# A change to a kernel

A Trainium2 kernel in raw Bass. Each change is traced through the code before it is run; then its result is given, and at the end why.

## The inputs

From the reference program:

~~~python
kernel_name = 'mk_gnn_resnorm_d1_gnn_r64_4ea468'
_drawn_inputs = setup_inputs
def setup_inputs(seed: int=0):
    np.random.seed(seed)
    _w = jnp.asarray
    def _rec_inputs():
        import jax
        import jax.numpy as jnp
        _gk = jax.random.key(seed)
        x = -8.776e-05 + 1 * jax.random.normal(jax.random.fold_in(_gk, 1), (100000, 256), jnp.float32)
        src = jax.random.randint(jax.random.fold_in(_gk, 2), (25000,), 0, 100000, jnp.int32)
        dst = jax.random.randint(jax.random.fold_in(_gk, 3), (25000,), 0, 100000, jnp.int32)
        _o = jnp.argsort(dst, stable=True)
        src = src[_o]
        dst = dst[_o]
        return (x, src, dst)
    x, src, dst = _rec_inputs()
    def _L0_gnn_setup():
        import jax, jax.numpy as jnp
        import numpy as np
        N_NODES = 20000
        N_EDGES = 5000
        D = 256
        N_LAYERS = 3
        BN_EPS = 1e-05
        key = jax.random.key(seed)
        ks = jax.random.split(key, 5)
        x = jax.random.normal(ks[0], (N_NODES, D), dtype=jnp.float32)
        src = jax.random.randint(ks[1], (N_EDGES,), 0, N_NODES)
        dst = jax.random.randint(ks[2], (N_EDGES,), 0, N_NODES)
        scale = 1.0 / np.sqrt(D)
        thetas = jax.random.normal(ks[3], (N_LAYERS, D, D), dtype=jnp.float32) * scale
        phis = jax.random.normal(ks[4], (N_LAYERS, D, D), dtype=jnp.float32) * scale
        gammas = jnp.ones((N_LAYERS, D), dtype=jnp.float32)
        betas = jnp.zeros((N_LAYERS, D), dtype=jnp.float32)
        return {'x': x, 'src': src, 'dst': dst, 'thetas': thetas, 'phis': phis, 'gammas': gammas, 'betas': betas}
    _L0_gnn_all = _L0_gnn_setup()
    _L0_gnn_in = {k: v for k, v in _L0_gnn_all.items() if k in ('thetas', 'phis', 'gammas', 'betas')}
    del _L0_gnn_all
    return {'x': x, 'src': src, 'dst': dst, 'L0_gnn_thetas': _L0_gnn_in['thetas'], 'L0_gnn_phis': _L0_gnn_in['phis'], 'L0_gnn_gammas': _L0_gnn_in['gammas'], 'L0_gnn_betas': _L0_gnn_in['betas']}
def setup_inputs(seed=0):
    import zlib
    import numpy as np
    out = dict(_drawn_inputs(seed))
    spreads = {'L0_gnn_gammas': (1.0, 0.2), 'L0_gnn_betas': (0.0, 0.1)}
    factors = {}
    for name, (base, spread) in spreads.items():
        noise = np.random.default_rng([zlib.crc32(name.encode()), seed]).standard_normal(out[name].shape)
        drawn = base * np.exp(spread * noise) if base else spread * noise
        out[name] = jnp.asarray(drawn.astype(out[name].dtype))
    for name, factor in factors.items():
        out[name] = (out[name] * factor).astype(out[name].dtype)
    return out
~~~

## The kernel

This version passes the check below. Parts that the changes do not touch are left out, as marked.

~~~python
import concourse.bass as bass
from concourse import mybir
from contextlib import ExitStack
def loop(engine, count, step, peeled=1):
    head = min(peeled, count - 1)
    for i in range(head):
        step(i, i == 0, False)
    if count - 1 > head:
        with engine.Fori(head, count - 1) as i:
            step(i, False, False)
    step(count - 1, count == 1, True)
class Chain:
    def __init__(self, engine, sem):
        self.engine, self.sem, self.base, self.count, self.per_step = engine, sem, 0, 0, None
    def step(self, i):
        if self.per_step is None and self.count:
            self.per_step = self.count
        self.base = 0 if self.per_step is None else i * self.per_step
        self.count = 0
    def mark(self, instruction):
        self.count += 1
        instruction.then_inc(self.sem, 1)
    def after(self):
        self.engine.wait_ge(self.sem, self.base + self.count)
def gnn_program(nc, x, src, dst, thetas, phis, gammas, betas, out):
    f32, i32 = mybir.dt.float32, mybir.dt.int32
# ... lines 27 to 30 left out
    P = 128
    N, D = x.shape
    E = src.shape[0]
    LAYERS = thetas.shape[0]
    KD = D // P
    EPS = 1e-5
    EP = -(-E // 1024) * 1024
    NT = EP // P
    TC = NT // 2
    G = 4
    GE = G * P
    STEPS = EP // (2 * GE)
    NG = 2 * STEPS
    LOW = 512
    LOW_BITS = 9
    HC = -(-(N + 1) // (2 * LOW))
# ... lines 47 to 53 left out
    BY_DVE = 2
    R = 6
# ... lines 56 to 65 stand in the diff
    sorted_meta = nc.dram_tensor("sorted_meta", (EP, 2), i32).ap()
    sorted_row = nc.dram_tensor("sorted_row", (EP + 2,), f32).ap()
    start_row = nc.dram_tensor("start_row", (EP,), bf16).ap()
# ... lines 69 to 75 stand in the diff
            return ctx.enter_context(nc.sbuf_tensor(name, shape, dt))
        def pb(name, shape, dt, ctx=whole):
            return ctx.enter_context(nc.psum_tensor(name, shape, dt))
        sort_signals, sorting_done = [], ExitStack()
        def signal(name):
            sort_signals.append(sorting_done.enter_context(nc.semaphore(name)))
            return sort_signals[-1]
        ident = sb("ident", [P, P], f32)
        ones = sb("ones", [P, P], f32)
        ones_bf = sb("ones_bf", [3, P], bf16)
        gat_src = sb("gat_src", [P, NT], i32)
        gat_dst = sb("gat_dst", [P, NT], i32)
        ask = sb("ask", [P, 2, G], i32)
# ... lines 89 to 94 stand in the diff
        bet = sb("bet", [P, KD, LAYERS], f32)
        sorting = ExitStack()
        with sorting:
# ... lines 98 to 109 left out
            with ExitStack() as ctx:
# ... lines 111 to 116 left out
                tp = [pb(f"tp{s}", [P, NT], f32, ctx) for s in range(2)]
# ... lines 118 to 127 left out
                with nc.Block() as block:
                    @block.sync
                    def _(sp):
# ... lines 131 to 156 left out
                    def _(pool):
# ... lines 158 to 178 left out
                    def _(dve):
# ... lines 180 to 198 left out
                    def _(pe):
                        pe.wait_ge(s_const, 1)
                        pe.wait_ge(s_rawf, 1)
                        for which in range(2):
                            for c in range(2):
                                last = nc.tensor.transpose(tp[which][:, c * TC:(c + 1) * TC], rawf[:, which, c, :], ident[0:TC, 0:TC])
                        last.then_inc(s_tp, 1)
# ... lines 206 to 211 left out
                base = sb("base", [HC, 2], f32, ctx)
# ... lines 213 to 224 left out
                        def step(i, first, last):
                            for b in range(2):
                                g = 2 * i + b
                                if not first:
                                    dve.wait_ge(hot_used, g - 1)
                                for j in range(G):
                                    t = G * g + j
                                    nc.vector.tensor_scalar(hot_high[:, b, j, :], iota_high[:], high_col[:, bass.ds(t, 1)], None, ALU.is_equal)
                                    ins = nc.vector.tensor_scalar(hot_low[:, b, j, :], iota_low[:], low_col[:, bass.ds(t, 1)], None, ALU.is_equal)
                                ins.then_inc(hot_ready, 1)
# ... lines 235 to 275 left out
                    def _(sp):
                        sp.wait_ge(s_table, 1)
                        sp.dma_start(position_table.rearrange("(c h l) o -> h c (l o)", c=2, l=LOW), table[:]).then_inc(s_stored, 16)
                        sp.wait_ge(s_stored, 16)
            with ExitStack() as ctx:
# ... lines 281 to 290 left out
                before = sb("before", [P, 2, G], f32, ctx)
# ... lines 292 to 302 left out
                with nc.Block() as block:
                    @block.sync
                    def _(sp):
                        def step(i, first, last):
                            for b in range(2):
                                g = 2 * i + b
                                if not first:
                                    sp.wait_ge(rows_ready, g - 1)
                                sp.dma_start(highs[:, b, :], high_row[bass.ds(g * GE, GE)].partition_broadcast(HC)).then_inc(highs_in[b], 16)
                                if not first:
                                    sp.wait_ge(keys_used, g - 1)
                                sp.dma_start(keys[:, b, :], src_row[bass.ds(g * GE, GE)].partition_broadcast(P)).then_inc(keys_in[b], 16)
                        loop(sp, STEPS, step)
# ... lines 316 to 381 left out
                    def _(dve):
# ... lines 383 to 430 left out
                    def _(pool):
                        def step(i, first, last):
                            for b in range(2):
                                g = 2 * i + b
                                pool.wait_ge(pos_ready, g + 1)
                                pool.nop(nofuse=True)
                                for j in range(G):
                                    nc.gpsimd.indirect_dma_start(sorted_meta[:, :], bass.IndirectOffsetOnAxis(ap=pos[:, b, j:j + 1], axis=0),
                                                                 row[:, b, j, :], None).then_inc(scattered[b], 16)
                        loop(pool, STEPS, step)
                        for b in range(2):
                            pool.wait_ge(scattered[b], 64 * STEPS)
                            pool.nop(nofuse=True)
# ... lines 444 to 449 left out
        def look_up(i, start=False):
            for b in range(2):
# ... lines 452 to 459 left out
                for j in range(G):
                    nc.gpsimd.indirect_dma_start(told[:, b, j:j + 1], None, position_table[:, :],
                                                 bass.IndirectOffsetOnAxis(ap=ask[:, b, j:j + 1], axis=0)).then_inc(pos_in[b], 16)
        layering = ExitStack()
        mask = sb("mask", [P, EP], bf16, layering)
        with ExitStack() as ctx:
# ... lines 466 to 468 left out
            nxt = sb("nxt", [TC, 2, P], f32, ctx)
            cols = sb("cols", [TC, 3, 2, P], f32, ctx)
# ... lines 471 to 476 stand in the diff
                                    "dst_cols")]
            m_in, row_out, shift_in, pens_out, mask_in = [whole.enter_context(nc.semaphore(n))
                                                          for n in ("m_in", "row_out", "shift_in", "pens_out", "mask_in")]
            with nc.Block() as block:
                @block.sync
                def _(sp):
# ... lines 483 to 485 left out
                    sp.dma_start(sorted_row[EP + 1:EP + 2].unsqueeze(0), edge[:, 1:2]).then_inc(row_out, 16)
                    sp.wait_ge(here_ready, 1)
                    sp.dma_start(sorted_row[1:EP + 1].rearrange("(c t p) -> t c p", c=2, p=P), here[:]).then_inc(row_out, 16)
# ... lines 489 to 498 left out
                def _(dve):
# ... lines 500 to 508 left out
                    nc.vector.tensor_copy(gat_dst[:], tp[1][:, :]).then_inc(dst_cols, 1)
# ... lines 510 to 514 left out
                    chain.mark(nc.vector.scalar_tensor_tensor(flag[:], here[:], float(N), nxt[:], ALU.is_ge, ALU.max))
                    chain.after()
# ... lines 517 to 524 stand in the diff
                        for c in range(2):
                            ins = nc.tensor.transpose(tp[s][:, c * TC:(c + 1) * TC], cols[:, s, c, :], ident[0:TC, 0:TC])
                        ins.then_inc(signal_, 1)
                    pe.wait_ge(dst_ready, 1)
                    turn(1, dst_turned)
                    pe.wait_ge(cols_ready, 1)
                    turn(0, tp_ready)
                    turn(2, tp_ready)
                @block.gpsimd
                def _(pool):
                    pool.wait_ge(dst_cols, 1)
                    for i in range(IN_MASKS):
                        look_up(i, i == 0)
        with nc.Block() as block:
            @block.gpsimd
            def _(pool):
                for spent in sort_signals:
                    pool.sem_clear(spent)
# ... lines 543 to 545 left out
        for layer in range(LAYERS):
            one = layer == 0
            more = layer < LAYERS - 1
            with ExitStack() as ctx:
                L = str(layer)
# ... lines 551 to 555 left out
                own = sb("own" + L, [P, 2, G, D], f32, ctx)
                idx = sb("idx" + L, [P, 2, 2, G], i32, ctx)
# ... lines 558 to 574 left out
                signals = [whole.enter_context(nc.semaphore(n + L)) for n in names]
                (idx_ready, j_turned, j_high, j_ready, i_high, i_ready, yz_ready, sum_ready,
                 agg_ready, sq_ready, row_turned, row_ready, s_dve) = signals[:13]
# ... lines 578 to 583 stand in the diff
                        def gather(i, first, last):
                            for b in range(2):
                                g = 2 * i + b
                                if layer == 1:
                                    pool.wait_ge(pos_kept, g + 1)
                                if not first:
# ... lines 590 to 595 stand in the diff
                                if one:
                                    ins = nc.gpsimd.tensor_copy(idx[:, b, 1, :], gat_src[:, bass.ds(G * g, G)])
                                ins.then_inc(idx_ready, 1)
                                pool.wait_ge(idx_ready, g + 1)
                                pool.nop(nofuse=True)
                                from_ = x if one else agg_rows[layer - 1]
                                for j in range(G):
                                    nc.gpsimd.indirect_dma_start(fresh[:, b, j, :], None, from_[:, :],
                                                                 bass.IndirectOffsetOnAxis(ap=idx[:, b, 0, j:j + 1], axis=0)).then_inc(j_in[b], 16)
                                if one:
                                    for j in range(G):
                                        nc.gpsimd.indirect_dma_start(own[:, b, j, :], None, x[:, :],
                                                                     bass.IndirectOffsetOnAxis(ap=idx[:, b, 1, j:j + 1], axis=0)).then_inc(i_in[b], 16)
# ... lines 609 to 625 left out
                    def _(sp):
                        sp.dma_start(w_raw[:, 0, :, :], thetas[layer].rearrange("(m o) i -> o m i", o=P)).then_inc(w_in, 16)
                        sp.dma_start(w_raw[:, 1, :, :], phis[layer].rearrange("(m o) i -> o m i", o=P)).then_inc(w_in, 16)
                        def load_pen(g, b):
                            sp.dma_start(pen[:, b, :], end_row[bass.ds(g * GE, GE)].unsqueeze(0)).then_inc(pen_in[b], 16)
                        def load_own(g, b):
# ... lines 632 to 640 stand in the diff
                        def store_cols(g, b):
# ... lines 642 to 644 left out
                        def step(i, first, last):
                            for b in range(2):
                                g = 2 * i + b
                                if not last:
                                    if not one:
                                        sp.wait_ge(i_full, g + 1)
# ... lines 651 to 656 stand in the diff
                                        store_rows(g - 2, b)
# ... lines 658 to 662 left out
                        for b in range(2):
# ... lines 664 to 669 stand in the diff
                        for s in range(2):
# ... lines 671 to 734 left out
                    def _(act):
# ... lines 736 to 778 left out
                    def _(dve):
# ... lines 780 to 835 left out
                        def link(ins):
                            n[0] += 1
                            ins.then_inc(s_dve, 1)
                            dve.wait_ge(s_dve, n[0])
# ... lines 840 to 844 left out
                        nc.vector.tensor_scalar(stat[:, 2, :], stat[:, 2, :], 0.0, EPS, ALU.max, ALU.add).then_inc(var_ready, 1)
# ... lines 846 to 848 left out
                        link(nc.vector.tensor_tensor(stat[:, 5, :], stat[:, 0, :], bn_a[:], ALU.mult))
# ... lines 850 to 867 stand in the diff
                              sb("sd" + kind, [P, 2, rows_], f32, ctx), sb("rstd" + kind, [P, 2, rows_], f32, ctx),
                              sb("shift" + kind, [P, 2, rows_], f32, ctx))
# ... lines 870 to 958 stand in the diff
                    for k in range(KD):
# ... lines 960 to 995 stand in the diff
                    def link(ins):
                        chain.mark(ins)
                        chain.after()
                    for k in range(KD):
                        ins = nc.vector.tensor_scalar(spread[:, k, :], ones[:], bn_b[:, k:k + 1], None, ALU.mult)
                    ins.then_inc(spread_ready, 1)
# ... lines 1002 to 1017 stand in the diff
                                dve.wait_ge(added_f, n + 1)
                            elif kind == "b" and r % 2 == 0:
                                dve.wait_ge(added_b, PAIRS * n + r // 2 + 1)
# ... lines 1021 to 1025 left out
                            ins = nc.vector.bn_aggr(aggr[0:np_, s, r, :], bstats[0:np_, s, r, :])
                        chain.mark(ins)
# ... lines 1028 to 1063 stand in the diff
                                                       bias=shift[0:np_, s, r:r + 1], scale=rstd[0:np_, s, r:r + 1])
                            if kind == "b" and r % 2:
# ... lines 1066 to 1129 stand in the diff
    import concourse.bacc as _bacc
    from concourse import mybir as _mybir
# ... lines 1132 to 1142 left out
~~~

## The check

Each version is built for the chip and then run in the instruction-level simulator with its race detector on. The run must end, and the outputs must be finite and agree with the reference within bounds. A version can fail by a data race, a semaphore race, a deadlock, NaN or inf, wrong values, a read of memory that it has not written, or a refusal by the build. The simulator fills memory that was never written with NaN and refuses most reads of bytes that still belong to an earlier tile.

## Change 1, to the kernel above

~~~diff
--- before.py
+++ after.py
@@ -56,10 +56,10 @@
     BLOCK_ROWS = P * R
     PAIRS = R // 2
     BLOCKS = N // BLOCK_ROWS
-    BLOCK_STEPS = BLOCKS // 4
     REST = N - BLOCKS * BLOCK_ROWS
     RR = max((r for r in range(2, R + 1, 2) if REST % r == 0 and REST // r <= P), default=0)
-    assert (REST == 0 or RR) and STEPS > 6 and BLOCK_STEPS > STEPS
+    assert (REST == 0 or RR) and STEPS > 6
+    assert R == 6 and all(((q * 171) >> 9) == q // 3 for q in range((N >> 8) + 1))
     src_row = nc.dram_tensor("src_row", (EP,), f32).ap()
     high_row = nc.dram_tensor("high_row", (EP,), f32).ap()
     position_table = nc.dram_tensor("position_table", (HIGHS * LOW, 1), i32).ap()
@@ -69,7 +69,7 @@
     end_row = nc.dram_tensor("end_row", (EP,), bf16).ap()
     agg_rows = [nc.dram_tensor(f"agg_rows{l}", (EP + 1, D), f32).ap() for l in range(LAYERS - 1)]
     agg_cols = [nc.dram_tensor(f"agg_cols{l}", (NG, P, KD * GE), f32).ap() for l in range(LAYERS)]
-    done_rows = nc.dram_tensor("done_rows", (EP, D), f32).ap()
+    own_rows = nc.dram_tensor("own_rows", (NG, P, G * D), f32).ap()
     whole = ExitStack()
     with whole:
         def sb(name, shape, dt, ctx=whole):
@@ -89,6 +89,7 @@
         told = sb("told", [P, 2, G], i32)
         gat_pos = sb("gat_pos", [P, NT], i32)
         put_src = sb("put_src", [P, NT], i32)
+        need = sb("need", [P, NG], i32)
         bn_a = sb("bn_a", [P, KD], f32)
         bn_b = sb("bn_b", [P, KD], f32)
         gam = sb("gam", [P, KD, LAYERS], f32)
@@ -471,6 +472,7 @@
             flag = sb("flag", [TC, 2, P], f32, ctx)
             pen = sb("pen", [TC, 2, 2, P], bf16, ctx)
             edge = sb("edge", [1, 2], f32, ctx)
+            third = sb("third", [P, NG], i32, ctx)
             tp = [pb(f"tq{s}", [P, NT], f32, ctx) for s in range(3)]
             (here_ready, edge_ready, pens_ready, cols_ready, tp_ready, s_dve, dst_ready, dst_turned, dst_cols) = [
                 signal(n) for n in ("here_ready", "edge_ready", "pens_ready", "cols_ready", "tp_ready", "s_dve4", "dst_ready", "dst_turned",
@@ -517,8 +519,16 @@
                     nc.vector.tensor_scalar(pen[:, 1, :, :], flag[:], END_PENALTY, None, ALU.mult).then_inc(pens_ready, 1)
                     nc.vector.scalar_tensor_tensor(cols[:, 2, :, :], flag[:], SKIP, here[:], ALU.mult, ALU.add).then_inc(cols_ready, 1)
                     dve.wait_ge(tp_ready, 2)
-                    for s, to in ((0, gat_src), (2, put_src)):
-                        nc.vector.tensor_copy(to[:], tp[s][:, :])
+                    nc.vector.tensor_copy(put_src[:], tp[2][:, :])
+                    chain.mark(nc.vector.tensor_copy(gat_src[:], tp[0][:, :]))
+                    chain.after()
+                    chain.mark(nc.vector.tensor_single_scalar(third[:], gat_src[:].rearrange("p (g j) -> p g j", j=G)[:, :, G - 1], 8, ALU.logical_shift_right))
+                    chain.after()
+                    chain.mark(nc.vector.tensor_scalar(third[:], third[:], 171.0, None, ALU.mult))
+                    chain.after()
+                    chain.mark(nc.vector.tensor_single_scalar(third[:], third[:], 9, ALU.logical_shift_right))
+                    chain.after()
+                    nc.vector.tensor_scalar(need[:], third[:], 1.0, None, ALU.add)
                 @block.tensor
                 def _(pe):
                     def turn(s, signal_):
@@ -578,6 +588,7 @@
                 i_turned, (j_full, i_full) = (signals[13], (None, None)) if one else (None, signals[13:])
                 j_in, i_in, pen_in, agg_out, row_out = [[whole.enter_context(nc.semaphore(f"{n}{b}_{L}")) for b in range(2)]
                                                         for n in ("j_in", "i_in", "pen_in", "agg_out", "row_out")]
+                own_out = [whole.enter_context(nc.semaphore(f"own_out{b}")) for b in range(2)] if one else None
                 with nc.Block() as block:
                     @block.gpsimd
                     def _(pool):
@@ -590,6 +601,7 @@
                                     pool.wait_ge(j_turned, g - 1)
                                     if one:
                                         pool.wait_ge(i_turned, g - 1)
+                                        pool.wait_ge(own_out[b], 16 * i)
                                     pool.nop(nofuse=True)
                                 cols = gat_dst if one else gat_pos
                                 ins = nc.gpsimd.tensor_copy(idx[:, b, 0, :], cols[:, bass.ds(G * g, G)])
@@ -632,9 +644,16 @@
                             if not one:
                                 sp.dma_start(own[:, b, :, :].rearrange("p a d -> p (a d)"),
                                              agg_cols[layer - 1][bass.ds(g, 1), :, :].rearrange("a p f -> p (a f)")).then_inc(i_in[b], 16)
+                        def store_own(g, i, b):
+                            sp.wait_ge(i_in[b], 64 * i + 64)
+                            sp.dma_start(own_rows[bass.ds(g, 1), :, :].rearrange("a p f -> p (a f)"),
+                                         own[:, b, :, :].rearrange("p a d -> p (a d)")).then_inc(own_out[b], 16)
                         for b in range(2):
                             load_own(b, b)
                             load_pen(b, b)
+                        if one:
+                            for b in range(2):
+                                store_own(b, 0, b)
                         def store_rows(g, b):
                             sp.wait_ge(row_ready, g + 1)
                             sp.dma_start(agg_rows[layer][bass.ds(g * GE, GE), :].rearrange("(a p) d -> p a d", p=P), rows[:, b, :, :]).then_inc(row_out[b], 16)
@@ -651,6 +670,8 @@
                                         load_own(g + 2, b)
                                     sp.wait_ge(yz_ready, 2 * g + 2)
                                     load_pen(g + 2, b)
+                                    if one:
+                                        store_own(g + 2, i + 1, b)
                                 if not (first and b == 0):
                                     store_cols(g - 1, 1 - b)
                                     if more and not first:
@@ -664,6 +685,8 @@
                             if more:
                                 sp.wait_ge(row_out[b], 16 * STEPS)
                             sp.wait_ge(agg_out[b], 16 * STEPS)
+                            if one:
+                                sp.wait_ge(own_out[b], 16 * STEPS)
                     @block.tensor
                     def _(pe):
                         pe.wait_ge(w_in, 32 * (layer + 1))
@@ -850,18 +873,22 @@
                         nc.vector.tensor_tensor(bn_b[:], bet[:, :, layer], stat[:, 5, :], ALU.subtract)
         layering.close()
         with ExitStack() as ctx:
+            NX = 7
+            SLOTS = 35
+            PUTS = 8
+            last_block = BLOCKS + (1 if REST else 0) - 1
+            shapes = [(P, R)] * BLOCKS + ([(REST // RR, RR)] if REST else [])
+            after_block = [(g + 1) * (last_block + 1) // SLOTS - 1 for g in range(SLOTS)]
+            groups_after = [[g for g in range(SLOTS) if after_block[g] == n] for n in range(last_block + 1)]
+            late_groups = range(SLOTS, NG)
             spread = sb("spread", [P, KD, P], f32, ctx)
-            base_row = sb("base_row", [P, 2, D], f32, ctx)
             base_part = sb("base_part", [P, 3, 2, D], bf16, ctx)
-            base_left = sb("base_left", [P, 2, 2, D], f32, ctx)
             base3 = sb("base3", [P, 2, D], bf16, ctx)
-            xin = sb("xin", [P, 4, R, D], f32, ctx)
-            xout = sb("xout", [P, 4, R, D], f32, ctx)
+            xb = sb("xb", [P, NX, R, D], f32, ctx)
+            slot = sb("slot", [P, SLOTS, G, D], f32, ctx)
             own = sb("own_f", [P, 2, KD, GE], f32, ctx)
-            act_cols = sb("act_cols", [P, 2, KD, GE], f32, ctx)
-            xs = sb("xs", [P, 2, G, D], f32, ctx)
-            yf = sb("yf", [P, 2, G, D], f32, ctx)
-            idx = sb("idx_f", [P, 2, G], i32, ctx)
+            base_row = slot[:, SLOTS - 1, 0:2, :]
+            base_left = [slot[:, SLOTS - 2, 2 * h:2 * h + 2, :] for h in range(2)]
             work = {}
             for kind, rows_ in (("b", R), ("f", G)):
                 work[kind] = (sb("bstats" + kind, [P, 2, rows_, 6], f32, ctx), sb("aggr" + kind, [P, 2, rows_, 2], f32, ctx),
@@ -870,89 +897,88 @@
             sum_ps = [pb(f"sum_ps{s}", [P, R, D], f32, ctx) for s in range(2)]
             fin_ps = pb("fin_ps", [P, G, D], f32, ctx)
             names = ("spread_ready", "spread_turned", "base_ready", "s_dve", "added_b", "added_f", "aggr_b", "aggr_f", "sd_b", "sd_f",
-                     "norm_b", "norm_f", "y_b", "y_f", "act_ready", "idx_ready")
+                     "norm_b", "norm_f", "y_b", "y_f", "act_ready", "stored")
             (spread_ready, spread_turned, base_ready, s_dve, added_b, added_f, aggr_b, aggr_f, sd_b, sd_f,
-             norm_b, norm_f, y_b, y_f, act_ready, idx_ready) = [whole.enter_context(nc.semaphore(n + "_o")) for n in names]
-            x_in, out_done = [[whole.enter_context(nc.semaphore(f"{n}{k}")) for k in range(4)] for n in ("x_in", "out_done")]
-            own_in, xs_in, done_out = [[whole.enter_context(nc.semaphore(f"{n}{b}_o")) for b in range(2)]
-                                       for n in ("own_in", "xs_in", "done_out")]
+             norm_b, norm_f, y_b, y_f, act_ready, stored) = [whole.enter_context(nc.semaphore(n + "_o")) for n in names]
+            x_in, out_done = [[whole.enter_context(nc.semaphore(f"{n}{k}")) for k in range(NX)] for n in ("x_in", "out_done")]
+            own_in, slot_in = [[whole.enter_context(nc.semaphore(f"{n}{b}_o")) for b in range(2)] for n in ("own_in", "slot_in")]
+            put = [whole.enter_context(nc.semaphore(f"put{b}")) for b in range(PUTS)]
             x_blocks = x[0:BLOCKS * BLOCK_ROWS, :].rearrange("(n p r) d -> n p (r d)", p=P, r=R)
             out_blocks = out[0:BLOCKS * BLOCK_ROWS, :].rearrange("(n p r) d -> n p (r d)", p=P, r=R)
-            tail = [(P, R)] * (BLOCKS - 4 * BLOCK_STEPS) + ([(REST // RR, RR)] if REST else [])
-            def stages(engine, step, tail_step, edges_over=lambda: None):
-                step(0, True, False, True, True)
-                with engine.Fori(1, STEPS - 1) as i:
-                    step(i, False, False, True, True)
-                step(STEPS - 1, False, False, True, False)
-                edges_over()
-                if BLOCK_STEPS - 1 > STEPS:
-                    with engine.Fori(STEPS, BLOCK_STEPS - 1) as i:
-                        step(i, False, False, False, False)
-                step(BLOCK_STEPS - 1, False, True, False, False)
-                for k in range(len(tail)):
-                    tail_step(k)
+            def rows_of(g):
+                if SLOTS <= g < SLOTS + NX:
+                    return xb[:, (last_block + 1 + g - SLOTS) % NX, 0:G, :]
+                return slot[:, g if g < SLOTS else g - SLOTS - NX, :, :]
+            def block_of(rows_, blocks, n):
+                return blocks[n, :, :] if n < BLOCKS else rows_[N - REST:N, :].rearrange("(p r) d -> p (r d)", r=RR)
+            def buffer_of(n):
+                np_, r_ = shapes[n]
+                return xb[0:np_, n % NX, 0:r_, :].rearrange("p r d -> p (r d)")
             with nc.Block() as block:
                 @block.sync
                 def _(sp):
-                    def load(i, k, np_=P, r_=R):
-                        if np_ == P and r_ == R:
-                            from_ = x_blocks[bass.ds(4 * i + k, 1), :, :].rearrange("a p f -> p (a f)")
+                    def load(n):
+                        sp.dma_start(buffer_of(n), block_of(x, x_blocks, n)).then_inc(x_in[n % NX], 16)
+                    def store(n):
+                        sp.wait_ge(y_b, PAIRS * (n + 1))
+                        sp.dma_start(block_of(out, out_blocks, n), buffer_of(n)).then_inc(out_done[n % NX], 16)
+                    def credit(n):
+                        sp.wait_ge(out_done[n % NX], 16 * (n // NX) + 16)
+                        sp.sem_inc(stored, 1)
+                    def load_cols(g):
+                        if g >= 2:
+                            sp.wait_ge(added_f, g - 1)
+                        sp.dma_start(own[:, g % 2, :, :].rearrange("p k f -> p (k f)"), agg_cols[LAYERS - 1][g, :, :]).then_inc(own_in[g % 2], 16)
+                    def load_rows(g):
+                        if g == SLOTS - 2:
+                            sp.wait_ge(base_ready, 1)
+                        if g >= SLOTS + NX:
+                            before = g - SLOTS - NX
+                            sp.wait_ge(put[before % PUTS], 64 * (before // PUTS) + 64)
+                        sp.dma_start(rows_of(g).rearrange("p a d -> p (a d)"), own_rows[g, :, :]).then_inc(slot_in[g % 2], 16)
+                    for n in range(NX - 2):
+                        load(n)
+                        if n < 2:
+                            load_cols(n)
+                            load_rows(n)
+                    for n in range(last_block + 1):
+                        store(n)
+                        if n >= 2:
+                            credit(n - 2)
+                        if n + NX - 2 <= last_block:
+                            load(n + NX - 2)
                         else:
-                            from_ = x[N - REST:N, :].rearrange("(p r) d -> p (r d)", r=RR)
-                        sp.dma_start(xin[0:np_, k, 0:r_, :].rearrange("p r d -> p (r d)"), from_).then_inc(x_in[k], 16)
-                    def load_own(g, b):
-                        sp.dma_start(own[:, b, :, :].rearrange("p k f -> p (k f)"),
-                                     agg_cols[LAYERS - 1][bass.ds(g, 1), :, :].rearrange("a p f -> p (a f)")).then_inc(own_in[b], 16)
-                    def store(i, k, np_=P, r_=R):
-                        sp.wait_ge(y_b, PAIRS * (4 * i + k + 1))
-                        if np_ == P and r_ == R:
-                            to = out_blocks[bass.ds(4 * i + k, 1), :, :].rearrange("a p f -> p (a f)")
-                        else:
-                            to = out[N - REST:N, :].rearrange("(p r) d -> p (r d)", r=RR)
-                        sp.dma_start(to, xout[0:np_, k, 0:r_, :].rearrange("p r d -> p (r d)")).then_inc(out_done[k], 16)
-                    for b in range(2):
-                        load_own(b, b)
-                    for k in range(4):
-                        load(0, k)
-                    def store_group(g, b):
-                        sp.wait_ge(y_f, g + 1)
-                        sp.dma_start(done_rows[bass.ds(g * GE, GE), :].rearrange("(a p) d -> p a d", p=P), yf[:, b, :, :]).then_inc(done_out[b], 16)
-                    def step(i, first, last, edges, ahead):
-                        for k in range(4):
-                            b = k // 2
-                            g = 2 * i + b
-                            if not last or k < len(tail):
-                                sp.wait_ge(added_b, PAIRS * (4 * i + k + 1))
-                                load(i + 1, k, *(tail[k] if last else ()))
-                            if k % 2 and ahead:
-                                sp.wait_ge(act_ready, g + 1)
-                                load_own(g + 2, b)
-                            if k or not first:
-                                store(i if k else i - 1, (k - 1) % 4)
-                            if k % 2 == 0 and edges and (k or not first):
-                                store_group(g - 1, 1 - b)
-                        if last:
-                            store(i, 3)
-                    stages(sp, step, lambda k: store(BLOCK_STEPS, k, *tail[k]), lambda: store_group(NG - 1, 1))
-                    for k in range(4):
-                        sp.wait_ge(out_done[k], 16 * (BLOCK_STEPS + (k < len(tail))))
-                    for b in range(2):
-                        sp.wait_ge(done_out[b], 16 * STEPS)
+                            load_rows(SLOTS + n + NX - 3 - last_block)
+                        for g in groups_after[n]:
+                            if 0 < g and g + 1 < SLOTS:
+                                load_cols(g + 1)
+                                load_rows(g + 1)
+                    load_cols(SLOTS)
+                    for n in (last_block - 1, last_block):
+                        credit(n)
+                        load_rows(SLOTS + n + NX - 1 - last_block)
+                    load_cols(SLOTS + 1)
+                    for g in range(SLOTS + NX, NG):
+                        load_rows(g)
+                        load_cols(g - NX + 2)
+                    for g in range(NG - NX + 2, NG):
+                        load_cols(g)
                 @block.gpsimd
                 def _(pool):
-                    def step(i, first, last):
-                        for b in range(2):
-                            g = 2 * i + b
-                            if not first:
-                                pool.wait_ge(added_f, g - 1)
-                                pool.nop(nofuse=True)
-                            nc.gpsimd.tensor_copy(idx[:, b, :], gat_src[:, bass.ds(G * g, G)]).then_inc(idx_ready, 1)
-                            pool.wait_ge(idx_ready, g + 1)
-                            pool.nop(nofuse=True)
-                            for j in range(G):
-                                nc.gpsimd.indirect_dma_start(xs[:, b, j, :], None, x[:, :],
-                                                             bass.IndirectOffsetOnAxis(ap=idx[:, b, j:j + 1], axis=0)).then_inc(xs_in[b], 16)
-                    loop(pool, STEPS, step)
+                    for g in range(NG):
+                        needed = pool.value_load(need[P - 1:P, g:g + 1], min_val=1, max_val=last_block + 1)
+                        pool.wait_ge(y_f, g + 1)
+                        pool.wait_ge(stored, needed)
+                        if g >= PUTS:
+                            pool.wait_ge(put[g % PUTS], 64 * (g // PUTS))
+                        pool.nop(nofuse=True)
+                        for j in range(G):
+                            t = G * g + j
+                            nc.gpsimd.indirect_dma_start(out[:, :], bass.IndirectOffsetOnAxis(ap=put_src[:, t:t + 1], axis=0),
+                                                         rows_of(g)[:, j, :], None, bounds_check=N - 1, oob_is_err=False).then_inc(put[g % PUTS], 16)
+                    for b in range(PUTS):
+                        pool.wait_ge(put[b], 64 * len(range(b, NG, PUTS)))
+                        pool.nop(nofuse=True)
                 @block.tensor
                 def _(pe):
                     pe.wait_ge(spread_ready, 1)
@@ -960,36 +986,35 @@
                         ins = nc.tensor.matmul(fin_ps[:, 0, k * P:(k + 1) * P], spread[:, k, :], ident[:], start=True, stop=True)
                     ins.then_inc(spread_turned, 1)
                     pe.wait_ge(base_ready, 1)
-                    def add_block(i, k, np_, r_, start):
-                        n = 4 * i + k
-                        pe.wait_ge(x_in[k], 16 * i + 16)
+                    def add_block(n):
+                        np_, r_ = shapes[n]
+                        pe.wait_ge(x_in[n % NX], 16 * (n // NX) + 16)
                         for q in range(0, r_, 2):
-                            if not start:
+                            if n >= 2:
                                 pe.wait_ge(y_b, PAIRS * (n - 2) + q // 2 + 1)
-                            to = sum_ps[k % 2][0:np_, q:q + 2, :].rearrange("p r d -> p (r d)")
-                            nc.tensor.matmul(to, ident[0:np_, 0:np_], xin[0:np_, k, q:q + 2, :].rearrange("p r d -> p (r d)"), start=True, stop=False)
+                            to = sum_ps[n % 2][0:np_, q:q + 2, :].rearrange("p r d -> p (r d)")
+                            nc.tensor.matmul(to, ident[0:np_, 0:np_], xb[0:np_, n % NX, q:q + 2, :].rearrange("p r d -> p (r d)"), start=True, stop=False)
                             ins = nc.tensor.matmul(to, ones_bf[0:3, 0:np_], base3[0:3, :, :].rearrange("p r d -> p (r d)"), start=False, stop=True)
                             ins.then_inc(added_b, 1 if q + 2 < r_ else PAIRS - q // 2)
-                    def add_group(i, b, start):
-                        g = 2 * i + b
-                        pe.wait_ge(xs_in[b], 64 * i + 64)
+                    def add_group(g):
+                        pe.wait_ge(slot_in[g % 2], 16 * (g // 2) + 16)
                         pe.wait_ge(act_ready, g + 1)
-                        if not start:
+                        if g:
                             pe.wait_ge(y_f, g)
                         for q in range(0, G, 2):
                             nc.tensor.matmul(fin_ps[:, q:q + 2, :].rearrange("p r d -> p (r d)"), ident[:],
-                                             xs[:, b, q:q + 2, :].rearrange("p r d -> p (r d)"), start=True, stop=False)
+                                             rows_of(g)[:, q:q + 2, :].rearrange("p r d -> p (r d)"), start=True, stop=False)
                             for j in (q, q + 1):
                                 for k in range(KD):
-                                    ins = nc.tensor.matmul(fin_ps[:, j, k * P:(k + 1) * P], act_cols[:, b, k, j * P:(j + 1) * P], ident[:],
+                                    ins = nc.tensor.matmul(fin_ps[:, j, k * P:(k + 1) * P], own[:, g % 2, k, j * P:(j + 1) * P], ident[:],
                                                            start=False, stop=(j == q + 1 and k == KD - 1))
                         ins.then_inc(added_f, 1)
-                    def step(i, first, last, edges, ahead):
-                        for k in range(4):
-                            add_block(i, k, P, R, first and k < 2)
-                            if k % 2 and edges:
-                                add_group(i, k // 2, first and k == 1)
-                    stages(pe, step, lambda k: add_block(BLOCK_STEPS, k, *tail[k], False))
+                    for n in range(last_block + 1):
+                        add_block(n)
+                        for g in groups_after[n]:
+                            add_group(g)
+                    for g in late_groups:
+                        add_group(g)
                 @block.vector
                 def _(dve):
                     chain = Chain(dve, s_dve)
@@ -1002,16 +1027,15 @@
                     dve.wait_ge(spread_turned, 1)
                     for r in range(2):
                         link(nc.vector.tensor_scalar(base_row[:, r, :], fin_ps[:, 0, :], 0.0, None, ALU.max))
-                    link(nc.vector.tensor_copy(base_part[:, 0, :, :], base_row[:]))
-                    link(nc.vector.tensor_tensor(base_left[:, 0, :, :], base_row[:], base_part[:, 0, :, :], ALU.subtract))
-                    link(nc.vector.tensor_copy(base_part[:, 1, :, :], base_left[:, 0, :, :]))
-                    link(nc.vector.tensor_tensor(base_left[:, 1, :, :], base_left[:, 0, :, :], base_part[:, 1, :, :], ALU.subtract))
-                    link(nc.vector.tensor_copy(base_part[:, 2, :, :], base_left[:, 1, :, :]))
+                    link(nc.vector.tensor_copy(base_part[:, 0, :, :], base_row))
+                    link(nc.vector.tensor_tensor(base_left[0], base_row, base_part[:, 0, :, :], ALU.subtract))
+                    link(nc.vector.tensor_copy(base_part[:, 1, :, :], base_left[0]))
+                    link(nc.vector.tensor_tensor(base_left[1], base_left[0], base_part[:, 1, :, :], ALU.subtract))
+                    link(nc.vector.tensor_copy(base_part[:, 2, :, :], base_left[1]))
                     link(nc.vector.tensor_scalar(base3[:], base_part[:, 0, :, :], ident[:, 0:1], None, ALU.mult))
                     link(nc.vector.scalar_tensor_tensor(base3[:], base_part[:, 1, :, :], ident[:, 1:2], base3[:], ALU.mult, ALU.add))
                     nc.vector.scalar_tensor_tensor(base3[:], base_part[:, 2, :, :], ident[:, 2:3], base3[:], ALU.mult, ALU.add).then_inc(base_ready, 1)
-                    set_up = chain.count
-                    def factors(kind, n, s, ps, aggr_, sd_, y_, norm_, np_, r_, base):
+                    def factors(kind, n, s, ps, aggr_, sd_, y_, norm_, np_, r_):
                         bstats, aggr, sd, rstd, shift = work[kind]
                         for r in range(r_):
                             if kind == "f" and r == 0:
@@ -1028,36 +1052,28 @@
                         chain.after()
                         nc.vector.tensor_scalar(sd[0:np_, s, 0:r_], aggr[0:np_, s, 0:r_, 1], EPS, None, ALU.add).then_inc(aggr_, 1)
                         dve.wait_ge(sd_, n + 1)
-                        if base:
+                        if n >= 2:
                             dve.wait_ge(y_, PAIRS * (n - 1) if kind == "b" else n - 1)
                         chain.mark(nc.vector.reciprocal(rstd[0:np_, s, 0:r_], sd[0:np_, s, 0:r_]))
                         chain.after()
                         nc.vector.scalar_tensor_tensor(shift[0:np_, s, 0:r_], aggr[0:np_, s, 0:r_, 0], -1.0, rstd[0:np_, s, 0:r_],
                                                        ALU.mult, ALU.mult).then_inc(norm_, 1)
-                    def of_block(i, k, np_, r_, start):
-                        factors("b", 4 * i + k, k % 2, sum_ps[k % 2], aggr_b, sd_b, y_b, norm_b, np_, r_, not start)
-                    def of_group(i, b, start):
-                        factors("f", 2 * i + b, b, fin_ps, aggr_f, sd_f, y_f, norm_f, P, G, not start)
-                    MARKS = 3
-                    def step(i, first, last, edges, ahead):
-                        chain.base = set_up + MARKS * (6 * i if edges else 6 * STEPS + 4 * (i - STEPS))
-                        chain.count = 0
-                        for k in range(4):
-                            of_block(i, k, P, R, first and k < 2)
-                            if k % 2 and edges:
-                                of_group(i, k // 2, first)
-                    def tail_step(k):
-                        chain.base, chain.count = set_up + MARKS * (6 * STEPS + 4 * (BLOCK_STEPS - STEPS) + k), 0
-                        of_block(BLOCK_STEPS, k, *tail[k], False)
-                    stages(dve, step, tail_step)
+                    def of_block(n):
+                        factors("b", n, n % 2, sum_ps[n % 2], aggr_b, sd_b, y_b, norm_b, *shapes[n])
+                    def of_group(g):
+                        factors("f", g, g % 2, fin_ps, aggr_f, sd_f, y_f, norm_f, P, G)
+                    for n in range(last_block + 1):
+                        of_block(n)
+                        for g in groups_after[n]:
+                            of_group(g)
+                    for g in late_groups:
+                        of_group(g)
                 @block.scalar
                 def _(act):
-                    def normalise(kind, n, s, ps, to, aggr_, sd_, norm_, np_, r_, freed):
+                    def normalise(kind, n, s, ps, to, aggr_, sd_, norm_, np_, r_):
                         _, _, sd, rstd, shift = work[kind]
                         act.wait_ge(aggr_, n + 1)
                         nc.scalar.activation(sd[0:np_, s, 0:r_], sd[0:np_, s, 0:r_], ACT.Sqrt).then_inc(sd_, 1)
-                        if freed:
-                            act.wait_ge(*freed)
                         act.wait_ge(norm_, n + 1)
                         for r in range(r_):
                             ins = nc.scalar.activation(to[0:np_, r, :], ps[0:np_, r, :], ACT.Identity,
@@ -1066,64 +1082,25 @@
                                 ins.then_inc(y_b, 1 if r + 1 < r_ else PAIRS - r // 2)
                         if kind == "f":
                             ins.then_inc(y_f, 1)
-                    def activate(g, i, b):
-                        act.wait_ge(own_in[b], 16 * i + 16)
+                    def activate(g):
+                        act.wait_ge(own_in[g % 2], 16 * (g // 2) + 16)
                         for k in range(KD):
-                            ins = nc.scalar.activation(act_cols[:, b, k, :], own[:, b, k, :], ACT.Relu, bias=bn_b[:, k:k + 1], scale=bn_a[:, k:k + 1])
+                            ins = nc.scalar.activation(own[:, g % 2, k, :], own[:, g % 2, k, :], ACT.Relu, bias=bn_b[:, k:k + 1], scale=bn_a[:, k:k + 1])
                         ins.then_inc(act_ready, 1)
-                    for b in range(2):
-                        activate(b, 0, b)
-                    def of_block(i, k, np_, r_):
-                        n = 4 * i + k
-                        freed = None if isinstance(i, int) and i == 0 else (out_done[k], 16 * i)
-                        normalise("b", n, k % 2, sum_ps[k % 2], xout[:, k, :, :], aggr_b, sd_b, norm_b, np_, r_, freed)
-                    def step(i, first, last, edges, ahead):
-                        for k in range(4):
-                            of_block(i, k, P, R)
-                            if k % 2 and edges:
-                                b = k // 2
-                                g = 2 * i + b
-                                normalise("f", g, b, fin_ps, yf[:, b, :, :], aggr_f, sd_f, norm_f, P, G, None if first else (done_out[b], 16 * i))
-                                if ahead:
-                                    activate(g + 2, i + 1, b)
-                    stages(act, step, lambda k: of_block(BLOCK_STEPS, k, *tail[k]))
-        with ExitStack() as ctx:
-            SLOTS = max(n for n in range(2, 6) if NG % n == 0)
-            yo = sb("yo", [P, SLOTS, G, D], f32, ctx)
-            idx = sb("idx_p", [P, SLOTS, G], i32, ctx)
-            idx_ready = whole.enter_context(nc.semaphore("idx_ready_p"))
-            yo_in, put = [[whole.enter_context(nc.semaphore(f"{n}{b}_p")) for b in range(SLOTS)] for n in ("yo_in", "put")]
-            with nc.Block() as block:
-                @block.sync
-                def _(sp):
-                    def step(i, first, last):
-                        for b in range(SLOTS):
-                            g = SLOTS * i + b
-                            if not first:
-                                sp.wait_ge(put[b], 64 * i)
-                                sp.nop(nofuse=True)
-                                sp.wait_ge(yo_in[b], 16 * i)
-                            sp.dma_start(yo[:, b, :, :], done_rows[bass.ds(g * GE, GE), :].rearrange("(a p) d -> p a d", p=P)).then_inc(yo_in[b], 16)
-                    loop(sp, NG // SLOTS, step)
-                @block.gpsimd
-                def _(pool):
-                    def step(i, first, last):
-                        for b in range(SLOTS):
-                            g = SLOTS * i + b
-                            if not first:
-                                pool.wait_ge(put[b], 64 * i)
-                                pool.nop(nofuse=True)
-                            nc.gpsimd.tensor_copy(idx[:, b, :], put_src[:, bass.ds(G * g, G)]).then_inc(idx_ready, 1)
-                            pool.wait_ge(idx_ready, g + 1)
-                            pool.wait_ge(yo_in[b], 16 * i + 16)
-                            pool.nop(nofuse=True)
-                            for j in range(G):
-                                nc.gpsimd.indirect_dma_start(out[:, :], bass.IndirectOffsetOnAxis(ap=idx[:, b, j:j + 1], axis=0),
-                                                             yo[:, b, j, :], None, bounds_check=N - 1, oob_is_err=False).then_inc(put[b], 16)
-                    loop(pool, NG // SLOTS, step)
-                    for b in range(SLOTS):
-                        pool.wait_ge(put[b], 64 * (NG // SLOTS))
-                        pool.nop(nofuse=True)
+                    def of_block(n):
+                        normalise("b", n, n % 2, sum_ps[n % 2], xb[:, n % NX, :, :], aggr_b, sd_b, norm_b, *shapes[n])
+                    def of_group(g):
+                        normalise("f", g, g % 2, fin_ps, rows_of(g), aggr_f, sd_f, norm_f, P, G)
+                    activate(0)
+                    for n in range(last_block + 1):
+                        of_block(n)
+                        for g in groups_after[n]:
+                            of_group(g)
+                            activate(g + 1)
+                    for g in late_groups:
+                        of_group(g)
+                        if g + 1 < NG:
+                            activate(g + 1)
 _INS = ['x', 'src', 'dst', 'L0_gnn_thetas', 'L0_gnn_phis', 'L0_gnn_gammas', 'L0_gnn_betas']
 def kernel(**inputs):
     import numpy as _np
~~~

### Trace

1. Hunks in order.
   - Constants: `BLOCK_STEPS` goes, and an assert on `q * 171 >> 9` comes.
   - `done_rows` becomes `own_rows` (NG, P, G*D). `need` [P, NG] and `third` are new.
   - DVE splits the `put_src` and `gat_src` copies and derives `need`.
   - Layer 0 gets `own_out`, a pool wait on it, `store_own`, and a final wait.
   - The output phase gets `xb` (7 buffers), `slot` (35), in-place `own`, and the semaphores `stored`, `slot_in`, `put`.
   - SP, Pool, PE, DVE and ACT are unrolled there. Scatters go straight to `out`, and the last phase is removed.

2. Numbers. N=100000, EP=25600, NT=200, TC=100, STEPS=25, NG=50. BLOCK_ROWS=768, so BLOCKS=130, REST=160, RR=4 (40 partitions), `last_block`=130. `after_block[g]` = (g+1)*131//35-1: g=0 gives 2, g=1 gives 6, g=32 gives 122, g=33 gives 126, g=34 gives 130.

3. Does the space fit?
   - Phase bytes per partition: `xb` 43008, `slot` 143360, `own` 8192, `spread` 1024, `base_part` 3072, `base3` 1024, work 528+352. Sum 200560.
   - The printed lasting buffers (`ident`, `ones`, `ones_bf`, index tables, `need`, `bn_*`, `gam`, `bet`) add about 4808, giving about 205368.
   - The Trainium skill gives about 208 KiB usable, 212992 bytes. About 7.6 KB remains, though lasting buffers in left-out lines cannot be counted.
   - PSUM is 3+3+2 = 8 banks, as before.

4. Is `need` right?
   - Edge order is `(c t p)`, so group g's last edge is partition 127 of tile 4g+3. That is column `G - 1` at `need[P - 1:P, g:g + 1]`.
   - `third` has P partitions and reads a [128, 50] view, so shapes match.
   - A source of 99999 gives 390 after the shift, 390*171=66690 (exact in fp32), shifted by 9 is 130, plus 1 is 131. That equals `max_val=last_block + 1`.
   - Each dependent step is followed by `chain.after()`, and Pool reads in a later Block. Closed.

5. Layer 0.
   - `store_own(g, i, b)` waits `i_in[b]` at 64*i+64, so four gathers have landed. Pool refills `own` only after `own_out[b]` reaches 16*i.
   - Does SP block itself? `store_own(g + 2, i + 1, b)` needs gather g+2, which needs `j_turned` and `i_turned` for g and the store of g. SP has already passed `yz_ready` 2g+2 and issued that store, so the gather can go on. No cycle shows.
   - The last trip skips the store; trip 23 stores groups 48 and 49, giving 25 per semaphore, matching `16 * STEPS`.

6. In-place `xb`.
   - ACT writes block n after `norm_b`, which DVE raises after `added_b` for all pairs, so PE has read it.
   - `load(n + NX - 2)` reuses the buffer of n-2 after `credit(n - 2)` waits its `out_done`.
   - The 40-partition block adds `PAIRS - r // 2` = 2 at r=3 after 1 at r=1, total 3. Closed.

7. `own` in place. `load_cols(g)` waits `added_f` at g-1, so group g-2 has been read; PE had waited `act_ready`, which ACT raises after `own_in`. Thus `own_in` has one transfer in flight per parity. Closed.

8. `base_row` and `base_left` live in slots 34 and 33. `load_rows(33)` waits `base_ready`, and 34 comes later on SP. The first read of each follows a linked write. Closed.

9. Late buffers. `rows_of(35)` is xb[131%7=5], block 124's buffer; at n=126 SP has just done `credit(124)`. Group 40 takes index 3, block 129; group 41 index 4, block 130. Both follow their credit. Groups 42 to 49 take slots 0 to 7 after `put[0..7]` reaches 64. The bytes are free in each case.

10. Scatter into `out`. Pool waits `y_f` g+1 and `stored` at the block count of the group's largest source; credits come in order after `out_done`, up to 131. The stores still in flight touch higher rows, provided the list is sorted by source, whose deciding lines are left out. `put[g % PUTS]` is waited at 64*(g//8) before reuse. Closed on the printed lines.

11. Can the tail hang? After the loop, `load_cols(35)` needs `added_f` 34, `load_cols(36)` needs 35, and `load_rows(42)` needs `put[0]`, which needs only `y_f` 1 and a credit already given. `load_cols(37)` needs 36. Every wait is on earlier work. No cycle.

12. `slot_in` has only two semaphores. PE waits `pe.wait_ge(slot_in[g % 2], 16 * (g // 2) + 16)`. Can two loads of one parity be in flight?
    - Early trips: at n=6, g=1, SP runs `load_cols(2)`, which waits `added_f` 1, then `load_rows(2)`. Group 0 has been added, so PE's wait for load 0 is past. A middle trip g=16: `load_cols(17)` waits 16, so group 15 is added before load 17. Ordered.
    - End: at n=122, g=32, load 33 is issued (parity 1). At n=126 the `else` arm calls `load_rows(SLOTS + n + NX - 3 - last_block)` = `load_rows(35)`, also parity 1, before `load_cols(34)` and with no `added_f` wait.

13. Does another wait order load 35 after PE's wait for 33? `store(126)` waits `y_b` 381. ACT does block 126 after `of_group(32)`, so group 32 is finished, but `add_group(33)` comes after `add_block(126)` on PE and DVE. `credit(124)` waits only `out_done`. Nothing SP has seen shows load 33 complete. PE waits `slot_in[1]` >= 272 for group 33, and both load 33 and load 35 can raise the count to it.

14. It repeats. Load 34 is issued at n=126, 36 at 127 and 38 at 129, all parity 0, while PE's wait 288 for group 34 comes after block 130. Loads 37, 39, 41 pile onto parity 1. Loads 42 to 49 wait `put`, which says nothing of load g-2.

15. Does sharing one queue save it? The Trainium skill's DMA page says completion is not FIFO per issuing engine, and that two DMAs in flight on one semaphore let a wait pass before the first has landed. The time between loads 33 and 35 makes the actual mix-up unlikely, but it is not an order. The removed phase had taken care here: its `sp.wait_ge(yo_in[b], 16 * i)` preceded each new load on the same semaphore. No such wait accompanies `slot_in`.

16. Weighing. Arithmetic, space, buffer reuse and waits for progress close. What remains is `slot_in`: from `load_rows(35)` onward unordered increments can meet PE's waits, on every schedule the same missing order. A premature PE read of a slot would follow from it. The forecast is a semaphore race at the change from early to late groups; the doubt is whether the detector treats transfers of one queue as ordered.

Verdict before the run: it fails with a semaphore race (chance of passing: 30 in 100).

### Result

The version failed with a semaphore race.

~~~text
SemaphoreRace: PE (I-8856) waits for semaphore $137 slot_in0_o >= 288, which can be met by SP (I-5773) (incremented it to 288) and also by SP (I-5778) (incremented it to 304): on hardware the wait may pass after either.
~~~

## Trying a fix

Steps 12 to 14 found this: PE's wait 288 on `slot_in0_o` is group 34's; 288 comes from load 34, 304 from load 36. A repair must separate them. Semaphores by `g % 8` suffice: load g follows a wait showing group g-8 added, and no load is delayed.

~~~diff
--- before.py
+++ after.py
@@ -877,4 +877,5 @@
             SLOTS = 35
             PUTS = 8
+            LOADS = NX + 1
             last_block = BLOCKS + (1 if REST else 0) - 1
             shapes = [(P, R)] * BLOCKS + ([(REST // RR, RR)] if REST else [])
@@ -902,5 +903,5 @@
              norm_b, norm_f, y_b, y_f, act_ready, stored) = [whole.enter_context(nc.semaphore(n + "_o")) for n in names]
             x_in, out_done = [[whole.enter_context(nc.semaphore(f"{n}{k}")) for k in range(NX)] for n in ("x_in", "out_done")]
-            own_in, slot_in = [[whole.enter_context(nc.semaphore(f"{n}{b}_o")) for b in range(2)] for n in ("own_in", "slot_in")]
+            own_in, slot_in = [[whole.enter_context(nc.semaphore(f"{n}{b}_o")) for b in range(c)] for n, c in (("own_in", 2), ("slot_in", LOADS))]
             put = [whole.enter_context(nc.semaphore(f"put{b}")) for b in range(PUTS)]
             x_blocks = x[0:BLOCKS * BLOCK_ROWS, :].rearrange("(n p r) d -> n p (r d)", p=P, r=R)
@@ -936,5 +937,5 @@
                             before = g - SLOTS - NX
                             sp.wait_ge(put[before % PUTS], 64 * (before // PUTS) + 64)
-                        sp.dma_start(rows_of(g).rearrange("p a d -> p (a d)"), own_rows[g, :, :]).then_inc(slot_in[g % 2], 16)
+                        sp.dma_start(rows_of(g).rearrange("p a d -> p (a d)"), own_rows[g, :, :]).then_inc(slot_in[g % LOADS], 16)
                     for n in range(NX - 2):
                         load(n)
@@ -998,5 +999,5 @@
                             ins.then_inc(added_b, 1 if q + 2 < r_ else PAIRS - q // 2)
                     def add_group(g):
-                        pe.wait_ge(slot_in[g % 2], 16 * (g // 2) + 16)
+                        pe.wait_ge(slot_in[g % LOADS], 16 * (g // LOADS) + 16)
                         pe.wait_ge(act_ready, g + 1)
                         if g:
~~~

Load 41 follows `load_cols(35)`, whose `added_f` 34 covers group 33; load 42 follows `load_cols(36)`, covering group 34; each later load follows the next such wait. Loads 34 to 40 have more margin. Six more semaphores likely fit. No wait is added, so progress and space stand. The doubt is a fault hidden behind this one, chiefly the runtime wait on `stored` or scatters into `out` beside block stores. Chance of passing: 76 in 100.

The patched version passed the check.

The pass confirms that eight semaphores part the increments; the patched version was not run on a chip. It cures the fault: no wait is added, so late loads keep their overlap, at the cost of six more semaphores. Whether those fit was likely, not certain, since left-out lines allocate some too; the build took them. The feared faults on `stored` and the scatters did not show. The printed code shows no other place to mend.

## Why change 1 failed

For a wait for at least a count that is reached by DMA increments of 16 not yet known to have landed, as here, an increment that it did not count must be ordered after the wait, or after the increments it counted. The Trainium skill's DMA page gives the hazard: two DMAs in flight on one semaphore can fill the count early, so a chip could be harmed, with PE reading part of a slot stale (not run). Before the change, Pool's `pool.wait_ge(added_f, g - 1)` preceded the gathers on `xs_in[b]` from the second trip on.

The trace in hindsight. The forecast was right. Steps 12 and 14 decided it, and they hold; step 14 has loads 34 and 36, the pair of the message. Step 13's "Nothing SP has seen shows load 33 complete" is too strong. Before load 35, SP waits in `credit(124)` for a store that it issued after load 33. Both transfers cover 128 partitions and so all 16 engines, and by the same DMA page an increment lands only after the earlier writes of its engine. The message does not report 33 against 35. No such store parts 34 from 36: `credit(125)` waits for a store issued before load 34. The result settles step 15's worry and step 16's doubt about "whether the detector treats transfers of one queue as ordered": here it does not. Step 10's sorting and step 3's unseen lasting buffers rested on left-out lines, and the patched version passed with both as they were.

To carry over. When a change prefetches further ahead with a semaphore picked by `g % 2`, check at each issue point, the drain of the pipeline included, that the consumer's wait for load g-2 is ordered before load g is issued, or that load g-2 is known to have landed by then; otherwise add such a wait, or use as many semaphores as loads can be issued ahead of the consumer's waits.
